# Level-1 patch gather in the tokenizer start-up: index layout, staging through DRAM, and the shared pixel memory

A Trainium2 kernel in raw Bass, reviewed for correctness before it was run.

## The reference

~~~python
import numpy as np
import jax
import jax.numpy as jnp
def _softmax(x, axis=-1):
    return jax.nn.softmax(x, axis=axis)
def _gelu(x):
    return jax.nn.gelu(x, approximate=True)
def _silu(x):
    return jax.nn.silu(x)
def _sigmoid(x):
    return jax.nn.sigmoid(x)
def _layernorm(x, axis=-1, eps=1e-05):
    m = jnp.mean(x, axis=axis, keepdims=True)
    v = jnp.var(x, axis=axis, keepdims=True)
    return (x - m) / jnp.sqrt(v + eps)
def _scatter_add(tgt, idx, src, axis=0):
    return tgt.at[idx].add(src)
def _segment_sum(src, seg, n):
    return jax.ops.segment_sum(src, seg, n)
kernel_name = 'mk_vit_tower_d1_tok_img768_r4_a4e7ed'
def setup_inputs(seed: int=0):
    np.random.seed(seed)
    _w = jnp.asarray
    def _rec_inputs():
        import jax
        import jax.numpy as jnp
        _rk = jax.random.key(seed)
        x = -0.000596345 + 1.00056 * jax.random.normal(jax.random.fold_in(_rk, 1), (16, 3, 64, 64), jnp.float32)
        return x
    x = _rec_inputs()
    def _L0_tok_setup():
        import jax, jax.numpy as jnp
        import numpy as np
        B = 16
        IMG = 64
        CH = 3
        EMBED = 64
        GP = 16
        PRE = [1, 2, 4]
        N_LEVELS = 3
        FUSED = EMBED * N_LEVELS
        def hilbert_flat_indices(n):
            t = np.arange(n * n, dtype=np.int64)
            x = np.zeros(n * n, dtype=np.int64)
            y = np.zeros(n * n, dtype=np.int64)
            s = 1
            while s < n:
                rx = 1 & t // 2
                ry = 1 & (t ^ rx)
                swap = ry == 0
                flip = swap & (rx == 1)
                x = np.where(flip, s - 1 - x, x)
                y = np.where(flip, s - 1 - y, y)
                x2 = np.where(swap, y, x)
                y2 = np.where(swap, x, y)
                x, y = (x2, y2)
                x = x + s * rx
                y = y + s * ry
                t = t // 4
                s *= 2
            return y * n + x
        def _level(x, idx, W, b, p, gp):
            Bsz, C, H, _ = x.shape
            h = H // p
            t = x.reshape(Bsz, C, h, p, h, p).transpose(0, 2, 4, 3, 5, 1).reshape(Bsz, h * h, p * p * C)
            t = t[:, idx]
            t = t.reshape(Bsz, h * h // gp, gp * p * p * C)
            return t @ W.T + b
        def _interp_linear(x, n_out):
            L = x.shape[1]
            pos = (jnp.arange(n_out, dtype=jnp.float32) + 0.5) * (L / n_out) - 0.5
            pos = jnp.clip(pos, 0.0, L - 1)
            i0 = jnp.floor(pos).astype(jnp.int32)
            i1 = jnp.minimum(i0 + 1, L - 1)
            w = (pos - i0).astype(x.dtype)
            return x[:, i0] * (1.0 - w)[None, :, None] + x[:, i1] * w[None, :, None]
        key = jax.random.key(seed)
        ks = jax.random.split(key, 9)
        inp = {'x': jax.random.normal(ks[0], (B, CH, IMG, IMG), jnp.float32)}
        for i, p in enumerate(PRE):
            din = CH * p * p * GP
            inp[f'W{i}'] = jax.random.normal(ks[1 + 2 * i], (EMBED, din), jnp.float32) * din ** (-0.5)
            inp[f'b{i}'] = jax.random.normal(ks[2 + 2 * i], (EMBED,), jnp.float32) * 0.02
        inp['Wf'] = jax.random.normal(ks[7], (FUSED, FUSED), jnp.float32) * FUSED ** (-0.5)
        inp['bf'] = jax.random.normal(ks[8], (FUSED,), jnp.float32) * 0.02
        for i, p in enumerate(PRE):
            inp[f'idx{i}'] = jnp.asarray(hilbert_flat_indices(IMG // p), jnp.int32)
        return inp
    _L0_tok_all = _L0_tok_setup()
    _L0_tok_in = {k: v for k, v in _L0_tok_all.items() if k in ('W0', 'b0', 'W1', 'b1', 'W2', 'b2', 'Wf', 'bf', 'idx0', 'idx1', 'idx2')}
    del _L0_tok_all
    def _L0_attn_setup():
        import jax, jax.numpy as jnp
        import numpy as np
        EMBED = 192
        HEADS = 12
        HEAD_DIM = EMBED // HEADS
        LN_EPS = 1e-05
        key = jax.random.key(seed)
        k1, k2, k3 = jax.random.split(key, 3)
        B, T = (2, 1024)
        x = jax.random.normal(k1, (B, T, EMBED), dtype=jnp.float32)
        w_qkv = jax.random.normal(k2, (EMBED, 3 * EMBED), dtype=jnp.float32) * EMBED ** (-0.5)
        w_out = jax.random.normal(k3, (EMBED, EMBED), dtype=jnp.float32) * EMBED ** (-0.5)
        b_out = jnp.zeros((EMBED,), dtype=jnp.float32)
        ln_g = jnp.ones((EMBED,), dtype=jnp.float32)
        ln_b = jnp.zeros((EMBED,), dtype=jnp.float32)
        return {'x': x, 'w_qkv': w_qkv, 'w_out': w_out, 'b_out': b_out, 'ln_g': ln_g, 'ln_b': ln_b}
    _L0_attn_all = _L0_attn_setup()
    _L0_attn_in = {k: v for k, v in _L0_attn_all.items() if k in ('w_qkv', 'w_out', 'b_out', 'ln_g', 'ln_b')}
    del _L0_attn_all
    def _L0_ffn_setup():
        import jax, jax.numpy as jnp
        import numpy as np
        D_MODEL = 192
        N_EXPERTS = 16
        TOP_K = 2
        D_FF = 4 * D_MODEL
        B, L = (4, 512)
        key = jax.random.key(seed)
        ks = jax.random.split(key, 6)
        s_in = 1.0 / np.sqrt(D_MODEL)
        s_ff = 1.0 / np.sqrt(D_FF)
        x = jax.random.normal(ks[0], (B, L, D_MODEL), dtype=jnp.float32)
        Wr = jax.random.uniform(ks[1], (N_EXPERTS, D_MODEL), jnp.float32, -s_in, s_in)
        W1 = jax.random.uniform(ks[2], (N_EXPERTS, D_MODEL, D_FF), jnp.float32, -s_in, s_in)
        b1 = jax.random.uniform(ks[3], (N_EXPERTS, D_FF), jnp.float32, -s_in, s_in)
        W2 = jax.random.uniform(ks[4], (N_EXPERTS, D_FF, D_MODEL), jnp.float32, -s_ff, s_ff)
        b2 = jax.random.uniform(ks[5], (N_EXPERTS, D_MODEL), jnp.float32, -s_ff, s_ff)
        return {'x': x, 'Wr': Wr, 'W1': W1, 'b1': b1, 'W2': W2, 'b2': b2}
    _L0_ffn_all = _L0_ffn_setup()
    _L0_ffn_in = {k: v for k, v in _L0_ffn_all.items() if k in ('Wr', 'W1', 'b1', 'W2', 'b2')}
    del _L0_ffn_all
    return {'x': x, 'L0_tok_W0': _L0_tok_in['W0'], 'L0_tok_b0': _L0_tok_in['b0'], 'L0_tok_W1': _L0_tok_in['W1'], 'L0_tok_b1': _L0_tok_in['b1'], 'L0_tok_W2': _L0_tok_in['W2'], 'L0_tok_b2': _L0_tok_in['b2'], 'L0_tok_Wf': _L0_tok_in['Wf'], 'L0_tok_bf': _L0_tok_in['bf'], 'L0_tok_idx0': _L0_tok_in['idx0'], 'L0_tok_idx1': _L0_tok_in['idx1'], 'L0_tok_idx2': _L0_tok_in['idx2'], 'L0_attn_w_qkv': _L0_attn_in['w_qkv'], 'L0_attn_w_out': _L0_attn_in['w_out'], 'L0_attn_b_out': _L0_attn_in['b_out'], 'L0_attn_ln_g': _L0_attn_in['ln_g'], 'L0_attn_ln_b': _L0_attn_in['ln_b'], 'L0_ffn_Wr': _L0_ffn_in['Wr'], 'L0_ffn_W1': _L0_ffn_in['W1'], 'L0_ffn_b1': _L0_ffn_in['b1'], 'L0_ffn_W2': _L0_ffn_in['W2'], 'L0_ffn_b2': _L0_ffn_in['b2']}
def reference(x, L0_tok_W0, L0_tok_b0, L0_tok_W1, L0_tok_b1, L0_tok_W2, L0_tok_b2, L0_tok_Wf, L0_tok_bf, L0_tok_idx0, L0_tok_idx1, L0_tok_idx2, L0_attn_w_qkv, L0_attn_w_out, L0_attn_b_out, L0_attn_ln_g, L0_attn_ln_b, L0_ffn_Wr, L0_ffn_W1, L0_ffn_b1, L0_ffn_W2, L0_ffn_b2):
    import jax
    import jax.numpy as jnp
    def _L0_tok_ref(x, W0, b0, W1, b1, W2, b2, Wf, bf, idx0, idx1, idx2):
        import jax, jax.numpy as jnp
        import numpy as np
        B = 16
        IMG = 64
        CH = 3
        EMBED = 64
        GP = 16
        PRE = [1, 2, 4]
        N_LEVELS = 3
        FUSED = EMBED * N_LEVELS
        def hilbert_flat_indices(n):
            t = np.arange(n * n, dtype=np.int64)
            x = np.zeros(n * n, dtype=np.int64)
            y = np.zeros(n * n, dtype=np.int64)
            s = 1
            while s < n:
                rx = 1 & t // 2
                ry = 1 & (t ^ rx)
                swap = ry == 0
                flip = swap & (rx == 1)
                x = np.where(flip, s - 1 - x, x)
                y = np.where(flip, s - 1 - y, y)
                x2 = np.where(swap, y, x)
                y2 = np.where(swap, x, y)
                x, y = (x2, y2)
                x = x + s * rx
                y = y + s * ry
                t = t // 4
                s *= 2
            return y * n + x
        def _level(x, idx, W, b, p, gp):
            Bsz, C, H, _ = x.shape
            h = H // p
            t = x.reshape(Bsz, C, h, p, h, p).transpose(0, 2, 4, 3, 5, 1).reshape(Bsz, h * h, p * p * C)
            t = t[:, idx]
            t = t.reshape(Bsz, h * h // gp, gp * p * p * C)
            return t @ W.T + b
        def _interp_linear(x, n_out):
            L = x.shape[1]
            pos = (jnp.arange(n_out, dtype=jnp.float32) + 0.5) * (L / n_out) - 0.5
            pos = jnp.clip(pos, 0.0, L - 1)
            i0 = jnp.floor(pos).astype(jnp.int32)
            i1 = jnp.minimum(i0 + 1, L - 1)
            w = (pos - i0).astype(x.dtype)
            return x[:, i0] * (1.0 - w)[None, :, None] + x[:, i1] * w[None, :, None]
        Ws = [(idx0, W0, b0, PRE[0]), (idx1, W1, b1, PRE[1]), (idx2, W2, b2, PRE[2])]
        outs = [_level(x, idx, W, b, p, GP) for idx, W, b, p in Ws]
        n_tokens = outs[0].shape[1]
        outs = [outs[0]] + [_interp_linear(o, n_tokens) for o in outs[1:]]
        y = jnp.concatenate(outs, axis=-1)
        return y @ Wf.T + bf
    def _L0_attn_ref(x, w_qkv, w_out, b_out, ln_g, ln_b):
        import jax, jax.numpy as jnp
        import numpy as np
        EMBED = 192
        HEADS = 12
        HEAD_DIM = EMBED // HEADS
        LN_EPS = 1e-05
        B, T, E = x.shape
        qkv = jnp.einsum('bte,ef->btf', x, w_qkv)
        q, k, v = jnp.split(qkv, 3, axis=-1)
        def split_heads(t):
            return t.reshape(B, T, HEADS, HEAD_DIM).transpose(0, 2, 1, 3)
        q, k, v = map(split_heads, (q, k, v))
        scores = jnp.einsum('bhtd,bhsd->bhts', q, k) / jnp.sqrt(jnp.float32(HEAD_DIM))
        attn = jax.nn.softmax(scores, axis=-1)
        out = jnp.einsum('bhts,bhsd->bhtd', attn, v)
        out = out.transpose(0, 2, 1, 3).reshape(B, T, E)
        y = jnp.einsum('bte,ef->btf', out, w_out) + b_out
        mu = jnp.mean(y, axis=-1, keepdims=True)
        var = jnp.var(y, axis=-1, keepdims=True)
        y = (y - mu) * jax.lax.rsqrt(var + LN_EPS) * ln_g + ln_b
        return y
    def _L0_ffn_ref(x, Wr, W1, b1, W2, b2):
        import jax, jax.numpy as jnp
        import numpy as np
        D_MODEL = 192
        N_EXPERTS = 16
        TOP_K = 2
        D_FF = 4 * D_MODEL
        B, L = (4, 512)
        logits = jnp.einsum('bld,ed->ble', x, Wr)
        probs = jax.nn.softmax(logits, axis=-1)
        top_p, top_idx = jax.lax.top_k(probs, TOP_K)
        gating = jnp.sum(jax.nn.one_hot(top_idx, N_EXPERTS, dtype=probs.dtype) * top_p[..., None], axis=-2)
        gate_e = jnp.moveaxis(gating, -1, 0)
        def step(y, params):
            W1e, b1e, W2e, b2e, ge = params
            h = jax.nn.gelu(jnp.einsum('bld,df->blf', x, W1e) + b1e, approximate=False)
            out = jnp.einsum('blf,fd->bld', h, W2e) + b2e
            return (y + ge[..., None] * out, None)
        y0 = jnp.zeros_like(x)
        y, _ = jax.lax.scan(step, y0, (W1, b1, W2, b2, gate_e))
        return x + y
    h = _L0_tok_ref(x, L0_tok_W0, L0_tok_b0, L0_tok_W1, L0_tok_b1, L0_tok_W2, L0_tok_b2, L0_tok_Wf, L0_tok_bf, L0_tok_idx0, L0_tok_idx1, L0_tok_idx2)
    h = h + _L0_attn_ref(_layernorm(h, axis=-1), L0_attn_w_qkv, L0_attn_w_out, L0_attn_b_out, L0_attn_ln_g, L0_attn_ln_b)
    h = h + _L0_ffn_ref(_layernorm(h, axis=-1), L0_ffn_Wr, L0_ffn_W1, L0_ffn_b1, L0_ffn_W2, L0_ffn_b2)
    return h
_drawn_inputs = setup_inputs
def setup_inputs(seed=0):
    import zlib
    import numpy as np
    out = dict(_drawn_inputs(seed))
    spreads = {'L0_attn_b_out': (0.0, 0.1), 'L0_attn_ln_g': (1.0, 0.2), 'L0_attn_ln_b': (0.0, 0.1)}
    factors = {'L0_ffn_Wr': 3.468,
     'L0_ffn_W1': 3.513,
     'L0_ffn_b1': 8.0,
     'L0_ffn_W2': 3.254,
     'L0_ffn_b2': 8.0}
    for name, (base, spread) in spreads.items():
        noise = np.random.default_rng([zlib.crc32(name.encode()), seed]).standard_normal(out[name].shape)
        drawn = base * np.exp(spread * noise) if base else spread * noise
        out[name] = jnp.asarray(drawn.astype(out[name].dtype))
    for name, factor in factors.items():
        out[name] = (out[name] * factor).astype(out[name].dtype)
    return out
~~~

## The kernel before

This version passed the check below.

Parts that the change does not touch are left out, as marked.

~~~python
import concourse.bass as bass
from concourse import mybir
from contextlib import ExitStack
def vit_tower(nc, x0, x1, x2, w0t, w1t, w2t, b012, wft, bf, idx0, idx1, idx2, w_qkv, w_out, b_out, ln_g, ln_b,
              wrt, ew1, eb1, ew2, eb2, c_ident, c_tri, c_interp1, c_interp2, c_iota, out):
    fp32, bf16, i32 = mybir.dt.float32, mybir.dt.bfloat16, mybir.dt.int32
    ALU, ACT, AX = mybir.AluOpType, mybir.ActivationFunctionType, mybir.AxisListType
    ds = bass.ds
    P = 128
    B, T, E = out.shape
    TT = T // P
    NT = B * TT
    GP = 16
    C0, C1, C2 = (a.shape[1] // B for a in (x0, x1, x2))
    T1, T2 = idx1.shape[0] // GP, idx2.shape[0] // GP
    EM = w0t.shape[1]
    KH = E // 2
    HD, HEADS = 16, E // 16
    U, HU = 4, HEADS // 4
    HH = HEADS // 2
    NPART = 3
    QPART, KPART = (0, 1, 2, 0, 1, 0), (0, 0, 0, 1, 1, 2)
    KS = len(QPART) * HD
    KM = KS + NPART
    NX1, NX2 = GP * C1 // KH, GP * C2 // KH
    NE, DM, FF = ew1.shape
    FC = FF // P
    TOPK = 2
    PAIRS = TOPK * NT
    NTILE = PAIRS + NE - 1
    CG = 8
    EPS = 1e-5
    SCALE = 1.0 / HD ** 0.5
    HILO = 512 // P
    x2_d = nc.dram_tensor("x2_rows", ((NT + 1) * P, E), fp32).ap()
    g2_d = nc.dram_tensor("level2_patches", (idx2.shape[0], x2.shape[1]), fp32).ap()
    qk_d = nc.dram_tensor("qk_parts", (2, 2, NPART, E, T), bf16).ap()
    acc_d = nc.dram_tensor("acc_rows", (NT * P + P, E), fp32).ap()
    ctx = ExitStack()
    with ctx:
        def sb(name, shape, dt=fp32):
            return ctx.enter_context(nc.sbuf_tensor(name, shape, dt))
        def ps(name, shape):
            return ctx.enter_context(nc.psum_tensor(name, shape, fp32))
        def sem(name):
            return ctx.enter_context(nc.semaphore(name))
        ident = sb("ident", [P, P])
        ident16 = sb("ident16", [P, P], bf16)
        tri = sb("tri", [P, P])
        ones = sb("ones", [P, P])
        mhalf = sb("mhalf", [P, TT])
        epsc = sb("epsc", [P, TT])
        bd = sb("bd", [P, P])
        rr = sb("rr", [P, T])
        bd2 = sb("bd2", [P, EM])
        rr2 = sb("rr2", [P, T])
        w1s = sb("w1s", [KH, NX1, EM])
        w2s = sb("w2s", [KH, NX2, EM])
        bias01 = sb("bias01", [P, 1])
        bias2 = sb("bias2", [EM, 1])
        wfa = sb("wfa", [P, E])
        wfb = sb("wfb", [EM + 1, E])
        wqkv = sb("wqkv", [KH, 2, 3 * E])
        wo = sb("wo", [KH, 2, E])
        wr = sb("wr", [KH, 2, NE])
        bout_b = sb("bout_b", [P, E])
        lng_b = sb("lng_b", [P, E])
        lnb_b = sb("lnb_b", [P, E])
        i0 = sb("i0", [P, TT, GP], i32)
        i1 = sb("i1", [T1, GP], i32)
        i2 = sb("i2", [P, T2 * GP // P], i32)
        n_shared, n_pixels = 17800, 6144
        shared = sb("shared", [P, n_shared])
        pixels = sb("pixels", [P, n_pixels])
        def carve(memory, size):
            at = [0]
            def part(shape, dt=fp32):
                n = 1
                for d in shape[1:]:
                    n *= d
                if dt == bf16:
                    n //= 2
                a = memory[0:shape[0], at[0]:at[0] + n]
                at[0] += n
                assert at[0] <= size
                if dt != fp32:
                    a = a.bitcast(dt)
                names = "abcd"[:len(shape) - 1]
                if len(shape) == 2:
                    return a
                return a.rearrange(f"p ({' '.join(names)}) -> p {' '.join(names)}",
                                   **dict(zip(names[1:], shape[2:])))
            return part
        early_pixels = carve(pixels, n_pixels)
        g2 = early_pixels([P, T2 * GP // P, B * C2])
        g1 = early_pixels([T1, GP, B * C1])
        g0 = early_pixels([P, TT, GP, B * C0])
        xs0 = sb("xs0", [P, TT, GP, C0])
        xs1 = sb("xs1", [T1, GP, C1])
        xs2 = [sb(f"xs2{p}", [T2, GP, C2]) for p in range(2)]
        x12T = sb("x12T", [KH, NX1 * T1 + NX2 * T2])
        y01 = sb("y01", [P, T])
        y2 = sb("y2", [EM + 1, T])
        hr = sb("hr", [P, NT, E])
        st1 = sb("st1", [P, TT, 6])
        mv1 = sb("mv1", [P, TT, 2])
        rs1 = sb("rs1", [P, TT])
        var1 = sb("var1", [P, TT])
        xn1 = sb("xn1", [P, TT, E])
        x1T = sb("x1T", [KH, 2, T])
        early = carve(shared, n_shared)
        qk = early([KH, 2, NPART, 2, T], bf16)
        qkr = [early([KH, 2 * T]) for which in range(2)]
        qs = [early([KM, HEADS, T], bf16) for p in range(2)]
        ks = [early([KM, HEADS, T], bf16) for p in range(2)]
        v = [sb(f"v{p}", [P, TT, HEADS, 2 * HD]) for p in range(2)]
        negmax = sb("negmax", [P, TT, HEADS])
        nmr = sb("nmr", [P, 2, TT, HH])
        nm = sb("nm", [P, 2, TT, NPART, HH], bf16)
        nmT = sb("nmT", [NPART * HH, 2, T], bf16)
        pT = [early([P, HU, 2 * T]) for p in range(2)]
        oT = sb("oT", [HU * 32, U, T])
        rden = sb("rden", [P, TT, HEADS])
        on = sb("on", [P, TT, HEADS, HD])
        onT = sb("onT", [KH, 2 * T])
        yb = sb("yb", [P, TT, E])
        st2 = sb("st2", [P, TT, 6])
        mv2 = sb("mv2", [P, TT, 2])
        rs2 = sb("rs2", [P, TT])
        var2 = sb("var2", [P, TT])
        yn = sb("yn", [P, TT, E])
        yg = sb("yg", [P, TT, E])
        yl = sb("yl", [P, TT, E])
        st3 = sb("st3", [P, TT, 6])
        mv3 = sb("mv3", [P, TT, 2])
        rs3 = sb("rs3", [P, TT])
        var3 = sb("var3", [P, TT])
        xrow = sb("xrow", [P, NT, E])
        x2T = sb("x2T", [KH, 2 * T])
        lg = sb("lg", [P, NT, NE])
        x2c = sb("x2c", [P, TT, E])
        padrow = sb("padrow", [P, E])
        tokid_i = sb("tokid_i", [P, NT], i32)
        padid_i = sb("padid_i", [P, 1], i32)
        late = carve(shared, n_shared)
        onehot = carve(pixels, n_pixels)
        iota = sb("iota", [P, P])
        r_mx = late([P, NT])
# ... lines 149 to 152 left out
        r_gate = [r_gates[:, k, :] for k in range(2)]
        r_eq = late([P, NT, NE])
        r_key = late([P, NT, NE])
        r_km = late([P, NT])
        r_hot = [late([P, NT, NE]) for k in range(2)]
        r_cnt = late([P, NT, NE])
        r_ta = [late([P, NT, NE]) for k in range(2)]
        r_sl = late([P, NT, NE])
        r_ci = late([P, NE], i32)
        r_ti = late([P, NE], i32)
        r_tn = late([P, NE])
        r_te = [late([P, NE]) for k in range(2)]
        r_base = late([P, NE])
        r_slf = late([P, TOPK, NT])
        r_sli = late([P, TOPK, NT], i32)
        r_hii = late([P, TOPK, NT], i32)
        r_hi = late([P, TOPK, NT])
        r_lo = late([P, TOPK, NT])
        r_id = late([P, TOPK, NT])
        r_pad = late([P, 1])
        oh_lo = [onehot([P, CG, P]) for p in range(2)]
        oh_hi = [onehot([P, CG, NTILE]) for p in range(2)]
        oh_v = [onehot([P, CG, 2, NTILE]) for p in range(2)]
        r_emp = late([P, NTILE])
        r_tt = late([P, NTILE, NE])
        r_tf = late([P, NTILE])
        tab = late([P, NTILE], i32)
        w1b = [late([KH + 1, 2, FF]) for p in range(2)]
        w2b = [late([P, FC, E]) for p in range(2)]
        b2b = [late([P, E]) for p in range(2)]
        xt = [late([P, E]) for p in range(2)]
        t_id = late([P, NTILE], i32)
        t_gate = late([P, NTILE])
        gid = [late([P, 1], i32) for p in range(2)]
        aid = [late([P, 1], i32) for p in range(2)]
        xtT = [late([KH + 1, 2, P]) for p in range(2)]
        hT = [late([P, FF]) for p in range(2)]
        ysum = [late([P, E]) for p in range(2)]
        yg8 = [late([P, E]) for p in range(2)]
        BK = ps("BK", [P, 8, 512])
        S, ST, M0, M1 = BK[:, 0:HU, :], BK[:, HU:2 * HU, :], BK[:, 6, :], BK[:, 7, :]
        H = [BK[:, 2 * p:2 * p + 2, :].rearrange("p b n -> p (b n)")[:, 0:FF] for p in range(2)]
        XT = [BK[:, 4 + p, :] for p in range(2)]
        Y = [BK[:, 6 + p, 0:E] for p in range(2)]
        names = ("ld_const ld_idx0 ld_idx1 ld_idx2 ga0 ga1 ga2 ld_w dve_init pool_init pool_zero ld_pad pool_xs "
                 "pe_xT pe_o12 pe_y pe_h pe_x1T pe_q pe_k pe_v pe_s pe_nmT pe_st pe_pv "
                 "pe_oT pe_onT pe_yat pe_x2T pe_lg act_xT act_o12 act_y act_x1T act_q act_k act_nmT act_exp "
                 "act_oT act_onT act_x2T dve_max dve_nmp dve_nm dve_on dve_rden dve_h dve_st1 dve_mv1 dve_x1 dve_q dve_k pool_q3 pool_k3 act_q2 act_k2 act_v "
                 "dve_yb dve_st2 dve_mv2 dve_yn dve_st3 dve_mv3 dve_x2 dve_lg pool_rs1 pool_rs2 pool_rs3 "
                 "ld_xs20 ld_xs21 st_g2 st_qk0 st_qk1 ld_qk0 ld_qk1 ld_mx0 ld_mx1 pool_var1 pool_var2 pool_var3 pool_ln pool_h2 pool_r st_acc "
                 "r_dve r_ls r_exp r_cnt pe_rank pe_tot r_id r_tab r_meta oh_hi oh_id oh_gate oh_pe st_x2 "
                 "m_x0 m_x1 m_wa0 m_wa1 m_wb0 m_wb1 m_b0 m_b1 m_tr m_xT m_s1 m_gelu m_s2 m_y m_yg m_add m_gid m_gid01 out_done").split()
        s = {n: sem(n) for n in names}
        N_QK = 16 * 2 * NPART
        n_const = 16 * 16
        block = ctx.enter_context(nc.Block())
        def over_images(eng, step):
            step(-2, 0, True, False, False, False, False)
            step(-1, 1, True, True, False, False, False)
            step(0, 0, True, True, True, False, False)
            step(1, 1, True, True, True, True, False)
            step(2, 0, True, True, True, True, True)
            with eng.Fori(1, B // 2 - 2) as k:
                step(2 * k + 1, 1, True, True, True, True, True)
                step(2 * k + 2, 0, True, True, True, True, True)
            step(B - 3, (B - 3) % 2, True, True, True, True, True)
            step(B - 2, (B - 2) % 2, False, True, True, True, True)
            step(B - 1, (B - 1) % 2, False, False, True, True, True)
            step(B, B % 2, False, False, False, True, True)
            step(B + 1, (B + 1) % 2, False, False, False, False, True)
        def apart(eng):
            eng.wait_ge(s["ld_const"], n_const)
        def more(n):
            return not isinstance(n, int) or n + 1 < B
        def half(i, p):
            return (i - p) // 2
        def wait_prev(eng, which, count):
            if not (isinstance(count, int) and count <= 0):
                eng.wait_ge(which, count)
        def moe_loads(sp):
            sp.wait_ge(s["r_tab"], 1)
            def expert(t):
                return sp.value_load(tab[0:1, ds(t, 1)], min_val=0, max_val=NE - 1)
            def first(t, p):
                e = expert(t)
                wait_prev(sp, s["m_s1"], t - 1)
                sp.dma_start(w1b[p][0:KH, :, :], ew1[ds(e, 1), :, :].rearrange("a (c p) f -> p (a c) f", p=KH)) \
                    .then_inc(s[f"m_wa{p}"], 16)
                sp.dma_start(w1b[p][KH:KH + 1, 1, :], eb1[ds(e, 1), :]).then_inc(s[f"m_wa{p}"], 16)
            def second(t, p):
                e = expert(t)
                wait_prev(sp, s["m_s2"], t - 1)
                sp.dma_start(w2b[p][:, :, :], ew2[ds(e, 1), :, :].rearrange("a (c p) d -> p (a c) d", p=P)) \
                    .then_inc(s[f"m_wb{p}"], 16)
                wait_prev(sp, s["m_y"], t - 1)
                sp.dma_start(b2b[p][:, :], eb2[ds(e, 1), :].rearrange("a d -> (a d)").partition_broadcast(P)) \
                    .then_inc(s[f"m_b{p}"], 16)
            first(0, 0)
            first(1, 1)
# ... lines 252 to 343 left out
        def moe_vector(dve):
# ... lines 345 to 351 left out
            V = nc.vector
# ... lines 353 to 379 left out
            while sh < NT:
                V.tensor_copy(r_ta[b][:, 0:sh, :], r_ta[a][:, 0:sh, :])
                then(V.tensor_tensor(r_ta[b][:, sh:NT, :], r_ta[a][:, sh:NT, :], r_ta[a][:, 0:NT - sh, :], ALU.add))
                a, b, sh = b, a, 2 * sh
            then(V.tensor_scalar(r_ci[:, :], r_ta[a][:, NT - 1, :], float(P - 1), None, ALU.add))
            then(V.tensor_scalar(r_ti[:, :], r_ci[:, :], P.bit_length() - 1, None, ALU.arith_shift_right))
            then(V.tensor_copy(r_tn[:, :], r_ti[:, :]))
            then(V.tensor_copy(r_te[0][:, :], r_tn[:, :]))
# ... lines 388 to 403 left out
            then(V.tensor_reduce(r_tf[:, :], r_tt[:, :, :], AX.X, ALU.add))
            V.tensor_scalar(tab[:, :], r_tf[:, :], float(NE - 1), None, ALU.min).then_inc(s["r_tab"], 1)
            then(V.tensor_copy(r_sli[:, :, :], r_slf[:, :, :]))
            then(V.tensor_scalar(r_hii[:, :, :], r_sli[:, :, :], P.bit_length() - 1, None, ALU.arith_shift_right))
            then(V.tensor_copy(r_hi[:, :, :], r_hii[:, :, :]))
            then(V.scalar_tensor_tensor(r_lo[:, :, :], r_hi[:, :, :], -float(P), r_slf[:, :, :], ALU.mult, ALU.add))
# ... lines 410 to 424 left out
            dve.wait_ge(s["oh_pe"], PAIRS // CG)
            then(V.tensor_scalar(r_emp[:, :], BK[:, 0, 0:NTILE], 0.0, None, ALU.is_equal))
            then(V.tensor_scalar(r_emp[:, :], r_emp[:, :], r_pad[:, 0:1], None, ALU.mult))
            V.tensor_copy(t_gate[:, :], BK[:, 0, NTILE:2 * NTILE])
            V.scalar_tensor_tensor(t_id[:, :], BK[:, 0, 0:NTILE], -1.0, r_emp[:, :], ALU.add, ALU.add) \
# ... lines 430 to 456 left out
        def moe_gpsimd(pool):
            gate = r_gates[:, :, :].rearrange("p k t -> p (k t)")
            for c in range(PAIRS // CG):
                pool.wait_ge(s["oh_hi"], c + 1)
                if c >= 2:
                    pool.wait_ge(s["oh_pe"], c - 1)
                nc.gpsimd.tensor_tensor(oh_v[c % 2][:, :, 1, :], oh_hi[c % 2][:, :, :],
                                        gate[:, c * CG:(c + 1) * CG].unsqueeze(2).to_broadcast([P, CG, NTILE]),
                                        ALU.mult).then_inc(s["oh_gate"], 1)
            pool.wait_ge(s["r_meta"], 1)
            pool.wait_ge(s["ld_pad"], 32)
            pool.wait_ge(s["st_x2"], 16)
            pool.wait_ge(s["st_acc"], 16)
            def rows(t, p):
                apart(pool)
                wait_prev(pool, s["m_tr"], t - 1)
                if isinstance(t, int) and t < 2:
                    nc.gpsimd.tensor_copy(gid[p][:, :], t_id[:, ds(t, 1)]).then_inc(s["m_gid01"], 1)
                    pool.wait_ge(s["m_gid01"], t + 1)
                else:
                    nc.gpsimd.tensor_copy(gid[p][:, :], t_id[:, ds(t, 1)]).then_inc(s["m_gid"], 1)
                    apart(pool)
                    pool.wait_ge(s["m_gid"], t - 1)
                nc.gpsimd.indirect_dma_start(xt[p][:, :], None, x2_d,
                                             bass.IndirectOffsetOnAxis(gid[p][:, :], 0)).then_inc(s[f"m_x{p}"], 16)
            def add(t, k, p):
                pool.wait_ge(s["m_y"], t + 1)
                wait_prev(pool, s["m_add"], 16 * t)
                nc.gpsimd.tensor_copy(aid[p][:, :], t_id[:, ds(t, 1)])
                nc.gpsimd.tensor_tensor(yg8[p][:, :], ysum[p][:, :], t_gate[:, ds(t, 1)].to_broadcast([P, E]),
                                        ALU.mult).then_inc(s["m_yg"], 1)
                apart(pool)
                pool.wait_ge(s["m_yg"], t + 1)
                nc.gpsimd.indirect_dma_start(acc_d, bass.IndirectOffsetOnAxis(aid[p][:, :], 0),
                                             yg8[p][:, :], None, compute_op=ALU.add).then_inc(s["m_add"], 16)
            for t in range(3):
                rows(t, t % 2)
            for t in range(2):
                rows(t + 3, (t + 3) % 2)
                add(t, t // 2, t % 2)
            with pool.Fori(1, (NTILE - 3) // 2) as k:
                rows(2 * k + 3, 1)
                add(2 * k, k, 0)
                rows(2 * k + 4, 0)
                add(2 * k + 1, k, 1)
            for t in range(NTILE - 3, NTILE):
                add(t, t // 2, t % 2)
        @block.sync
        def _(sp):
            sp.dma_start(i0[:, :, :], idx0.rearrange("(c p g) -> p c g", c=TT, g=GP)).then_inc(s["ld_idx0"], 16)
            sp.dma_start(i2[:, :], idx2.rearrange("(p c) -> p c", p=P)).then_inc(s["ld_idx2"], 16)
            sp.dma_start(i1[:, :], idx1.rearrange("(p g) -> p g", g=GP)).then_inc(s["ld_idx1"], 16)
            consts = [
                (ident[:, :], c_ident), (tri[:, :], c_tri), (iota[:, :], c_iota),
                (w1s[:, :, :], w1t.rearrange("(c p) e -> p c e", p=KH)),
                (w2s[:, :, :], w2t.rearrange("(c p) e -> p c e", p=KH)),
                (bias01[:, :], b012[0:P, :]), (bias2[:, :], b012[P:P + EM, :]),
                (wfa[:, :], wft[0:P, :]), (wfb[0:EM, :], wft[P:E, :]), (wfb[EM:EM + 1, :], bf),
                (wqkv[:, :, :], w_qkv.rearrange("(c p) n -> p c n", p=KH)),
                (wo[:, :, :], w_out.rearrange("(c p) n -> p c n", p=KH)),
                (wr[:, :, :], wrt.rearrange("(c p) n -> p c n", p=KH)),
                (bout_b[:, :], b_out.partition_broadcast(P)), (lng_b[:, :], ln_g.partition_broadcast(P)),
                (lnb_b[:, :], ln_b.partition_broadcast(P)),
            ]
            for dst, src in consts:
                sp.dma_start(dst, src).then_inc(s["ld_const"], 16)
            sp.wait_ge(s["dve_init"], 1)
            for dst, src in ((bd[0:GP * C0, 0:EM], w0t), (rr[P - T1:P, :], c_interp1), (rr2[0:T2, :], c_interp2)):
                sp.dma_start(dst, src).then_inc(s["ld_w"], 16)
            sp.wait_ge(s["pool_init"], 3)
            sp.dma_start(x2_d[NT * P:NT * P + P, :], padrow[:, :]).then_inc(s["ld_pad"], 16)
            sp.dma_start(acc_d[NT * P:NT * P + P, :], padrow[:, :]).then_inc(s["ld_pad"], 16)
            def a_mx(i, p, v):
                sp.wait_ge(s["act_nmT"], 2 * i + v + 1)
                sp.dma_start(qs[p][KS:KM, v * HH:(v + 1) * HH, :], nmT[:, v, :]).then_inc(s[f"ld_mx{v}"], 16)
            def st_qk(n, p, which):
                apart(sp)
                sp.wait_ge(s["pool_k3" if which else "pool_q3"], n + 1)
                sp.dma_start(qk_d[p, which].rearrange("b (c r) t -> r b c t", r=KH), qk[:, which, :, :, :]) \
                    .then_inc(s[f"st_qk{p}"], 16)
            def ld_qk(p, m, which):
                sp.wait_ge(s[f"st_qk{p}"], 32 * m + 16 * which + 16)
                at, src = 0, qk_d[p, which]
                for kb in range(NPART):
                    nq = NPART - kb
                    dst = (ks if which else qs)[p][at * HD:(at + nq) * HD, :, :]
                    part = (src[kb:kb + 1].to_broadcast([nq, E, T]) if which else src[0:nq])
                    sp.dma_start(dst, part.rearrange("b (d h) t -> b d h t", d=HD)).then_inc(s[f"ld_qk{p}"], 16)
                    at += nq
            def f_xs2(n, p):
                wait_prev(sp, s["pe_xT"], n - 1)
                sp.dma_start(xs2[p][:, :, :], g2_d.rearrange("(t g) (b c) -> b t g c", g=GP, c=C2)[ds(n, 1)]
                             .rearrange("a t g c -> (a t) g c")).then_inc(s[f"ld_xs2{p}"], 16)
            def step(i, p, ta, tb, att, clo, fin):
                n, q = i + 1, 1 - p
                if att:
                    a_mx(i, p, 0)
                if tb:
                    m = half(n, q)
                    st_qk(n, q, 0)
                    ld_qk(q, m, 0)
                    st_qk(n, q, 1)
                if att:
                    a_mx(i, p, 1)
                if tb:
                    ld_qk(q, m, 1)
                if att:
                    sp.wait_ge(s["pe_st"], U * i + U)
                if ta and more(i + 2):
                    f_xs2(i + 3, q)
            sp.wait_ge(s["ga2"], 16 * (T2 * GP // P))
            sp.dma_start(g2_d.rearrange("(p c) n -> p c n", p=P), g2[:, :, :]).then_inc(s["st_g2"], 16)
            sp.wait_ge(s["st_g2"], 16)
            f_xs2(0, 0)
            over_images(sp, step)
            sp.wait_ge(s["pool_r"], B)
            sp.dma_start(x2_d[0:NT * P, :].rearrange("(t p) e -> p t e", p=P), xrow[:, :, :]).then_inc(s["st_x2"], 16)
            sp.dma_start(acc_d[0:NT * P, :].rearrange("(t p) e -> p t e", p=P), hr[:, :, :]).then_inc(s["st_acc"], 16)
            moe_loads(sp)
        @block.tensor
        def _(pe):
            pe.wait_ge(s["ld_const"], n_const)
            pe.wait_ge(s["ld_w"], 48)
            pe.wait_ge(s["dve_init"], 3)
            def transpose(dst, src, n):
                return nc.tensor.matmul(dst, src, ident[0:n, 0:n], start=True, stop=True, is_transpose=True)
            def f_xT(n, p):
                for c in range(TT):
                    transpose(M0[0:GP * C0, c * P:(c + 1) * P], xs0[:, c, :, :].rearrange("p g c -> p (g c)"), P)
                f = xs1[:, :, :].rearrange("p g c -> p (g c)")
                for c in range(NX1):
                    transpose(M0[0:KH, T + c * T1:T + (c + 1) * T1], f[:, c * KH:(c + 1) * KH], T1)
                f = xs2[p][:, :, :].rearrange("p g c -> p (g c)")
                at = T + NX1 * T1
                for c in range(NX2):
                    last = transpose(M0[0:KH, at + c * T2:at + (c + 1) * T2], f[:, c * KH:(c + 1) * KH], T2)
                last.then_inc(s["pe_xT"], 1)
            def f_o12(n):
                pe.wait_ge(s["act_xT"], n + 1)
                for c in range(NX1):
                    nc.tensor.matmul(M0[P - T1:P, 0:EM], x12T[:, c * T1:(c + 1) * T1], w1s[:, c, :],
                                     start=(c == 0), stop=(c == NX1 - 1))
                at = NX1 * T1
                for c in range(NX2):
                    last = nc.tensor.matmul(M0[0:T2, EM:2 * EM], x12T[:, at + c * T2:at + (c + 1) * T2],
                                            w2s[:, c, :], start=(c == 0), stop=(c == NX2 - 1))
                last.then_inc(s["pe_o12"], 1)
            def f_y(n):
                pe.wait_ge(s["act_o12"], n + 1)
                nc.tensor.matmul(M0[:, 0:T], bd[:, :], rr[:, :], start=True, stop=True)
                nc.tensor.matmul(M0[0:EM, T:2 * T], bd2[:, :], rr2[:, :], start=True, stop=True) \
                    .then_inc(s["pe_y"], 1)
            def f_h(n):
                pe.wait_ge(s["act_y"], n + 1)
                for c in range(TT):
                    o = M0[:, c * E:(c + 1) * E]
                    nc.tensor.matmul(o, y01[:, c * P:(c + 1) * P], wfa[:, :], start=True, stop=False)
                    last = nc.tensor.matmul(o, y2[:, c * P:(c + 1) * P], wfb[:, :], start=False, stop=True)
                last.then_inc(s["pe_h"], 1)
            def f_x1T(n):
                pe.wait_ge(s["dve_x1"], n + 1)
                for c in range(2):
                    for t in range(TT):
# ... lines 620 to 790 left out
        def _(act):
            act.wait_ge(s["ld_const"], n_const)
            def f_xT(n):
                act.wait_ge(s["pe_xT"], n + 1)
                wait_prev(act, s["pe_y"], n)
                nc.scalar.activation(rr[0:GP * C0, :], M0[0:GP * C0, 0:T], ACT.Copy)
                nc.scalar.activation(x12T[:, :], M0[0:KH, T:2 * T], ACT.Copy).then_inc(s["act_xT"], 1)
            def f_o12(n):
                act.wait_ge(s["pe_o12"], n + 1)
                nc.scalar.activation(bd[P - T1:P, EM:2 * EM], M0[P - T1:P, 0:EM], ACT.Copy)
                nc.scalar.activation(bd2[0:T2, :], M0[0:T2, EM:2 * EM], ACT.Copy) \
                    .then_inc(s["act_o12"], 1)
# ... lines 803 to 891 left out
        def _(dve):
# ... lines 893 to 974 left out
            def b_yn(j):
                dve.wait_ge(s["pool_rs2"], j + 1)
                wait_prev(dve, s["pool_h2"], j)
                normalize(lambda t: yn[:, t, :], lambda t: yb[:, t, :], mv2, rs2).then_inc(s["dve_yn"], 1)
            def b_stats(j):
                apart(dve)
                dve.wait_ge(s["pool_h2"], j + 1)
                wait_prev(dve, s["pool_rs3"], j)
                norm_stats(lambda t: hr[:, ds(TT * j + t, 1), :].rearrange("p a e -> p (a e)"),
                           st3, mv3, s["dve_st3"], s["dve_mv3"], j)
            def b_x2(j):
                dve.wait_ge(s["pool_rs3"], j + 1)
                wait_prev(dve, s["pool_r"], j)
                wait_prev(dve, s["pe_x2T"], j)
                normalize(lambda t: x2c[:, t, :], lambda t: hr[:, ds(TT * j + t, 1), :].rearrange("p a e -> p (a e)"),
# ... lines 990 to 1001 left out
                    a_max(i, 1)
                if clo:
                    b_on(j, 1)
                if att:
                    a_nm(i, 0)
                if tb:
                    f_qk(n, 0, SCALE, s["act_q"], s["dve_q"])
                if att:
                    a_max(i, 2)
                if tb:
                    f_qk(n, 1, 1.0, s["act_k"], s["dve_k"])
                if att:
                    a_max(i, 3)
                if clo:
                    b_yb(j)
                if att:
                    a_nm(i, 1)
                if clo:
                    b_yst(j)
                if fin:
                    b_x2(j2)
                if clo:
                    b_yn(j)
                if ta:
                    f_h(n2)
                if fin:
                    b_lg(j2)
                if ta:
                    f_hst(n2)
                if clo:
                    b_stats(j)
                if ta:
                    f_x1(n2)
            over_images(dve, step)
            moe_vector(dve)
        @block.gpsimd
        def _(pool):
            nc.gpsimd.memset(mhalf[:, :], -0.5)
            nc.gpsimd.memset(epsc[:, :], EPS)
            nc.gpsimd.memset(padrow[:, :], 0.0).then_inc(s["pool_init"], 1)
            pool.wait_ge(s["pool_init"], 1)
            nc.gpsimd.iota(padid_i[:, :], [[0, 1]], base=NT * P + 1, channel_multiplier=1) \
                .then_inc(s["pool_init"], 1)
            nc.gpsimd.iota(tokid_i[:, :], [[P, NT]], base=1, channel_multiplier=1).then_inc(s["pool_init"], 1)
            pool.wait_ge(s["ld_idx2"], 16)
            for c in range(T2 * GP // P):
                nc.gpsimd.indirect_dma_start(g2[:, c, :], None, x2,
                                             bass.IndirectOffsetOnAxis(i2[:, c:c + 1], 0)).then_inc(s["ga2"], 16)
            pool.wait_ge(s["ld_idx1"], 16)
            for g in range(GP):
                nc.gpsimd.indirect_dma_start(g1[:, g, :], None, x1,
                                             bass.IndirectOffsetOnAxis(i1[:, g:g + 1], 0)).then_inc(s["ga1"], 16)
            pool.wait_ge(s["ld_idx0"], 16)
            for c in range(TT):
                for g in range(GP):
                    nc.gpsimd.indirect_dma_start(g0[:, c, g, :], None, x0,
                                                 bass.IndirectOffsetOnAxis(i0[:, c, g:g + 1], 0)) \
                        .then_inc(s["ga0"], 16)
            for k, n in (("ga1", GP), ("ga0", TT * GP)):
                pool.wait_ge(s[k], 16 * n)
            def f_xs(n):
                wait_prev(pool, s["pe_xT"], n)
                nc.gpsimd.tensor_copy(xs1[:, :, :], g1[:, :, ds(n * C1, C1)])
                nc.gpsimd.tensor_copy(xs0[:, :, :, :].rearrange("p t g c -> p (t g) c"),
                                      g0[:, :, :, ds(n * C0, C0)].rearrange("p t g c -> p (t g) c")) \
                    .then_inc(s["pool_xs"], 1)
            def rsqrt(rs, mv, var, ready, free, added, done, n):
                pool.wait_ge(ready, n + 1)
                wait_prev(pool, free, n)
                nc.gpsimd.tensor_tensor(var[:, :], mv[:, :, 1], epsc[:, :], ALU.add).then_inc(added, 1)
                pool.wait_ge(added, n + 1)
                nc.gpsimd.tensor_tensor(rs[:, :], var[:, :], mhalf[:, :], ALU.pow).then_inc(done, 1)
            def f_qk3(n, which, ready, done):
                pool.wait_ge(ready, n + 1)
                nc.gpsimd.tensor_tensor(qk[:, which, 2, :, :].rearrange("p h t -> p (h t)"), qkr[which][:, :],
                                        qk[:, which, 1, :, :].rearrange("p h t -> p (h t)"),
                                        ALU.subtract).then_inc(done, 1)
            def step(i, p, ta, tb, att, clo, fin):
                n2, n, j, j2 = i + 2, i + 1, i - 1, i - 2
                if tb:
                    f_qk3(n, 0, s["act_q2"], s["pool_q3"])
                    f_qk3(n, 1, s["act_k2"], s["pool_k3"])
                if clo:
                    hj = hr[:, ds(TT * j, TT), :]
                    rsqrt(rs2, mv2, var2, s["dve_mv2"], s["dve_yn"], s["pool_var2"], s["pool_rs2"], j)
                    pool.wait_ge(s["dve_yn"], j + 1)
                    nc.gpsimd.tensor_tensor(yg[:, :, :], yn[:, :, :], lng_b[:, :].unsqueeze(1).to_broadcast([P, TT, E]),
                                            ALU.mult).then_inc(s["pool_ln"], 1)
                    pool.wait_ge(s["pool_ln"], 2 * j + 1)
                    nc.gpsimd.tensor_tensor(yl[:, :, :], yg[:, :, :], lnb_b[:, :].unsqueeze(1).to_broadcast([P, TT, E]),
                                            ALU.add).then_inc(s["pool_ln"], 1)
                    pool.wait_ge(s["pool_ln"], 2 * j + 2)
                    nc.gpsimd.tensor_tensor(hj, hj, yl[:, :, :], ALU.add).then_inc(s["pool_h2"], 1)
                    apart(pool)
                    pool.wait_ge(s["pool_h2"], j + 1)
                if fin:
                    hj2 = hr[:, ds(TT * j2, TT), :]
                    pool.wait_ge(s["dve_x2"], j2 + 1)
                    nc.gpsimd.tensor_copy(xrow[:, ds(TT * j2, TT), :], x2c[:, :, :])
                    nc.gpsimd.tensor_tensor(hj2, hj2, x2c[:, :, :], ALU.add).then_inc(s["pool_r"], 1)
                if ta:
                    rsqrt(rs1, mv1, var1, s["dve_mv1"], s["dve_x1"], s["pool_var1"], s["pool_rs1"], n2)
                if clo:
                    rsqrt(rs3, mv3, var3, s["dve_mv3"], s["dve_x2"], s["pool_var3"], s["pool_rs3"], j)
                if ta and more(n2):
                    f_xs(n2 + 1)
            f_xs(0)
            over_images(pool, step)
            moe_gpsimd(pool)
# ... lines 1111 to 1121 left out
def kernel(**inputs):
# ... lines 1123 to 1128 left out
    B, C, H, _ = x.shape
    T, P = 256, 128
# ... lines 1131 to 1137 left out
    arrays = {
        "x0": patches(1), "x1": patches(2), "x2": patches(4),
        "w0t": a[k + "W0"].T, "w1t": a[k + "W1"].T, "w2t": a[k + "W2"].T,
        "b012": np.concatenate([a[k + "b0"], a[k + "b1"], a[k + "b2"]])[:, None],
        "wft": a[k + "Wf"].T, "bf": a[k + "bf"][None, :],
        "idx0": a[k + "idx0"], "idx1": a[k + "idx1"], "idx2": a[k + "idx2"],
        "w_qkv": w_qkv, "w_out": a["L0_attn_w_out"], "b_out": a["L0_attn_b_out"],
        "ln_g": a["L0_attn_ln_g"], "ln_b": a["L0_attn_ln_b"], "wrt": a["L0_ffn_Wr"].T,
        "ew1": a["L0_ffn_W1"], "eb1": a["L0_ffn_b1"], "ew2": a["L0_ffn_W2"], "eb2": a["L0_ffn_b2"],
        "c_ident": np.eye(P, dtype=np.float32), "c_tri": np.triu(np.ones((P, P), np.float32), 1),
        "c_interp1": _interpolation(a[k + "idx1"].size // 16, T),
        "c_interp2": _interpolation(a[k + "idx2"].size // 16, T),
        "c_iota": np.tile(np.arange(P, dtype=np.float32), (P, 1)),
# ... lines 1151 to 1153 left out
    args = [nc.dram_tensor(n, v.shape, mybir.dt.from_np(v.dtype), kind="ExternalInput").ap()
            for n, v in arrays.items()]
    args.append(nc.dram_tensor("out", (B, T, 192), mybir.dt.float32, kind="ExternalOutput").ap())
# ... lines 1157 to 1160 left out
~~~

## The change

The level-1 patch rows were gathered with sixteen indirect DMAs of 64 partitions each. The new version gathers them with eight indirect DMAs that use all 128 partitions, writes the rows to a DRAM scratch tensor, and reads them back in the 64-partition token layout that `f_xs` expects. The read-back reuses the memory of the finished gather buffers `g2` and `g1r`, so the `pixels` arena shrinks to what the later one-hot buffers need.

~~~diff
--- before.py
+++ after.py
@@ -32,8 +32,9 @@
     EPS = 1e-5
     SCALE = 1.0 / HD ** 0.5
     HILO = 512 // P
     x2_d = nc.dram_tensor("x2_rows", ((NT + 1) * P, E), fp32).ap()
+    g1_d = nc.dram_tensor("level1_patches", (idx1.shape[0], x1.shape[1]), fp32).ap()
     g2_d = nc.dram_tensor("level2_patches", (idx2.shape[0], x2.shape[1]), fp32).ap()
     qk_d = nc.dram_tensor("qk_parts", (2, 2, NPART, E, T), bf16).ap()
     acc_d = nc.dram_tensor("acc_rows", (NT * P + P, E), fp32).ap()
     ctx = ExitStack()
@@ -66,11 +67,11 @@
         bout_b = sb("bout_b", [P, E])
         lng_b = sb("lng_b", [P, E])
         lnb_b = sb("lnb_b", [P, E])
         i0 = sb("i0", [P, TT, GP], i32)
-        i1 = sb("i1", [T1, GP], i32)
+        i1 = sb("i1", [P, T1 * GP // P], i32)
         i2 = sb("i2", [P, T2 * GP // P], i32)
-        n_shared, n_pixels = 17800, 6144
+        n_shared, n_pixels = 17800, 5840
         shared = sb("shared", [P, n_shared])
         pixels = sb("pixels", [P, n_pixels])
         def carve(memory, size):
             at = [0]
@@ -92,10 +93,11 @@
                                    **dict(zip(names[1:], shape[2:])))
             return part
         early_pixels = carve(pixels, n_pixels)
         g2 = early_pixels([P, T2 * GP // P, B * C2])
-        g1 = early_pixels([T1, GP, B * C1])
+        g1r = early_pixels([P, T1 * GP // P, B * C1])
         g0 = early_pixels([P, TT, GP, B * C0])
+        g1 = carve(pixels, n_pixels)([T1, GP, B * C1])
         xs0 = sb("xs0", [P, TT, GP, C0])
         xs1 = sb("xs1", [T1, GP, C1])
         xs2 = [sb(f"xs2{p}", [T2, GP, C2]) for p in range(2)]
         x12T = sb("x12T", [KH, NX1 * T1 + NX2 * T2])
@@ -198,9 +200,9 @@
                  "pe_xT pe_o12 pe_y pe_h pe_x1T pe_q pe_k pe_v pe_s pe_nmT pe_st pe_pv "
                  "pe_oT pe_onT pe_yat pe_x2T pe_lg act_xT act_o12 act_y act_x1T act_q act_k act_nmT act_exp "
                  "act_oT act_onT act_x2T dve_max dve_nmp dve_nm dve_on dve_rden dve_h dve_st1 dve_mv1 dve_x1 dve_q dve_k pool_q3 pool_k3 act_q2 act_k2 act_v "
                  "dve_yb dve_st2 dve_mv2 dve_yn dve_st3 dve_mv3 dve_x2 dve_lg pool_rs1 pool_rs2 pool_rs3 "
-                 "ld_xs20 ld_xs21 st_g2 st_qk0 st_qk1 ld_qk0 ld_qk1 ld_mx0 ld_mx1 pool_var1 pool_var2 pool_var3 pool_ln pool_h2 pool_r st_acc "
+                 "ld_xs20 ld_xs21 st_g2 st_g1 ld_g1 st_qk0 st_qk1 ld_qk0 ld_qk1 ld_mx0 ld_mx1 pool_var1 pool_var2 pool_var3 pool_ln pool_h2 pool_r st_acc "
                  "r_dve r_ls r_exp r_cnt pe_rank pe_tot r_id r_tab r_meta oh_hi oh_id oh_gate oh_pe st_x2 "
                  "m_x0 m_x1 m_wa0 m_wa1 m_wb0 m_wb1 m_b0 m_b1 m_tr m_xT m_s1 m_gelu m_s2 m_y m_yg m_add m_gid m_gid01 out_done").split()
         s = {n: sem(n) for n in names}
         N_QK = 16 * 2 * NPART
@@ -504,9 +506,9 @@
         @block.sync
         def _(sp):
             sp.dma_start(i0[:, :, :], idx0.rearrange("(c p g) -> p c g", c=TT, g=GP)).then_inc(s["ld_idx0"], 16)
             sp.dma_start(i2[:, :], idx2.rearrange("(p c) -> p c", p=P)).then_inc(s["ld_idx2"], 16)
-            sp.dma_start(i1[:, :], idx1.rearrange("(p g) -> p g", g=GP)).then_inc(s["ld_idx1"], 16)
+            sp.dma_start(i1[:, :], idx1.rearrange("(p c) -> p c", p=P)).then_inc(s["ld_idx1"], 16)
             consts = [
                 (ident[:, :], c_ident), (tri[:, :], c_tri), (iota[:, :], c_iota),
                 (w1s[:, :, :], w1t.rearrange("(c p) e -> p c e", p=KH)),
                 (w2s[:, :, :], w2t.rearrange("(c p) e -> p c e", p=KH)),
@@ -565,9 +567,13 @@
                 if ta and more(i + 2):
                     f_xs2(i + 3, q)
             sp.wait_ge(s["ga2"], 16 * (T2 * GP // P))
             sp.dma_start(g2_d.rearrange("(p c) n -> p c n", p=P), g2[:, :, :]).then_inc(s["st_g2"], 16)
+            sp.wait_ge(s["ga1"], 16 * (T1 * GP // P))
+            sp.dma_start(g1_d.rearrange("(p c) n -> p c n", p=P), g1r[:, :, :]).then_inc(s["st_g1"], 16)
             sp.wait_ge(s["st_g2"], 16)
+            sp.wait_ge(s["st_g1"], 16)
+            sp.dma_start(g1[:, :, :], g1_d.rearrange("(t g) n -> t g n", g=GP)).then_inc(s["ld_g1"], 16)
             f_xs2(0, 0)
             over_images(sp, step)
             sp.wait_ge(s["pool_r"], B)
             sp.dma_start(x2_d[0:NT * P, :].rearrange("(t p) e -> p t e", p=P), xrow[:, :, :]).then_inc(s["st_x2"], 16)
@@ -1047,19 +1053,19 @@
             for c in range(T2 * GP // P):
                 nc.gpsimd.indirect_dma_start(g2[:, c, :], None, x2,
                                              bass.IndirectOffsetOnAxis(i2[:, c:c + 1], 0)).then_inc(s["ga2"], 16)
             pool.wait_ge(s["ld_idx1"], 16)
-            for g in range(GP):
-                nc.gpsimd.indirect_dma_start(g1[:, g, :], None, x1,
-                                             bass.IndirectOffsetOnAxis(i1[:, g:g + 1], 0)).then_inc(s["ga1"], 16)
+            for c in range(T1 * GP // P):
+                nc.gpsimd.indirect_dma_start(g1r[:, c, :], None, x1,
+                                             bass.IndirectOffsetOnAxis(i1[:, c:c + 1], 0)).then_inc(s["ga1"], 16)
             pool.wait_ge(s["ld_idx0"], 16)
             for c in range(TT):
                 for g in range(GP):
                     nc.gpsimd.indirect_dma_start(g0[:, c, g, :], None, x0,
                                                  bass.IndirectOffsetOnAxis(i0[:, c, g:g + 1], 0)) \
                         .then_inc(s["ga0"], 16)
-            for k, n in (("ga1", GP), ("ga0", TT * GP)):
-                pool.wait_ge(s[k], 16 * n)
+            pool.wait_ge(s["ga0"], 16 * TT * GP)
+            pool.wait_ge(s["ld_g1"], 16)
             def f_xs(n):
                 wait_prev(pool, s["pe_xT"], n)
                 nc.gpsimd.tensor_copy(xs1[:, :, :], g1[:, :, ds(n * C1, C1)])
                 nc.gpsimd.tensor_copy(xs0[:, :, :, :].rearrange("p t g c -> p (t g) c"),
~~~

## The check

The check is the build for the chip, then a run in the instruction-level simulator with its race detector on. The run must end, and the outputs must be finite and agree with the reference within bounds. The ways it can end:

A. it passes
B. a data race: two accesses to the same memory (SBUF, PSUM or DRAM) that nothing orders, a PSUM bank conflict among them
C. a semaphore race: a wait that different increments can meet, or an increment or clear that is not ordered with a wait and can change what the wait sees
D. deadlock or hang: instructions wait on each other for ever, whether the build finds the cycle, the simulator stops, or the run times out
E. NaN or inf turns up in an output or on the way
F. wrong values: finite, but they differ from the reference by more than the check allows
G. a read of memory that was never written or still holds another tile's data, or an access out of bounds
H. the build refuses the kernel: no space, an operand or instruction that the hardware rules do not allow, or a check of the builder such as low-precision accumulation
I. the chip stops the program with an error

## The review, before the run

**Overlap in `pixels` (most risk).** With B=16, C1=12, C2=48, T1=64 and T2=16, the floats per partition are as follows.
- `g2` is 2·768 = 1536, at [0,1536).
- `g1r` is 8·192 = 1536, at [1536,3072).
- `g0` is 2·16·48 = 1536, at [3072,4608).
- `g1` comes from a fresh `carve` and takes 16·192 = 3072 floats, at [0,3072) on partitions 0–63.

So `g1` lies exactly over `g2` and `g1r` and does not reach `g0`. The `ld_g1` DMA must therefore follow the gathers into both buffers and the stores out of both.

Sync waits `ga2` ≥ 32 before the `g2` store and `ga1` ≥ 128 before the `g1r` store. It then waits `st_g2` ≥ 16 and `st_g1` ≥ 16 before issuing `sp.dma_start(g1[:, :, :], ...)`. Every earlier write and read of those bytes is covered. `g0` gathers may still be in flight, but they are disjoint.

**DRAM round trip.** `g1_d` is written by the `st_g1` DMA and read by the `ld_g1` DMA on the same queue. The Trainium skill's "DMA: Bandwidth & Descriptors" says that queue order alone does not order such a pair. The wait on the full `st_g1` count does. The `g2_d` read in `f_xs2(0, 0)` still follows the `st_g2` wait.

**Layout.** `i1[p,c]` holds `idx1[8p+c]`, so `g1r[p,c]` is `x1[idx1[8p+c]]`. The store `"(p c) n -> p c n"` puts it in row 8p+c. The load `"(t g) n -> t g n"` gives `g1[t,g] = x1[idx1[16t+g]]`, which is what the old gather produced. All of `g1r` is written before the store, and all 64×3072 of `g1` is written by the load. Dtypes stay fp32 and int32.

**Semaphores.** `ga1` gets 8·16 = 128, and the only visible wait is for 128. `st_g1` and `ld_g1` each have one DMA of 16 and one wait for 16. `ga0` gets 32·16 = 512, and Pool waits for 512. No wait asks for a partial count of several DMAs in flight. The list grows from about 117 names to 119, against the 256 on the core, of which some are reserved.

**Pool's read of `g1`.** Pool no longer waits `ga1`; it waits `ld_g1` ≥ 16 before `f_xs(0)`. `ld_g1` follows `ga1` through Sync, so the read is ordered.

**Deadlock.** Pool issues all gathers before it waits on `ld_g1`. Sync loads the indices first, and the `pool_init` increments it needs precede Pool's gathers. Sync's path to `ld_g1` needs only `ga2`, `ga1` and its own stores. There is no cycle.

**Later reuse as one-hot memory.** `oh_lo` takes 2048, `oh_hi` 2·8·79 = 1264 and `oh_v` 2·8·2·79 = 2528. The sum is 5840, exactly the new `n_pixels`, and `assert at[0] <= size` admits equality. `g0` now also meets `oh_hi` over [3072,3312). Its last reader is the `f_xs` copy that increments `pool_xs`, many stages before `moe_vector`. The old `g1` already met `oh_lo` and `oh_hi` under the same ordering.

The `st_g1` read of partitions 64–127 is ordered before the one-hot writes through Sync's wait and the later `ld_xs2` chain. The old `st_g2` read relied on the same path.

**Build.** The arena and `i1` both shrink. The new gathers have the same 128-partition form as `g2[:, c, :]`. `g1_d` is 1024×192, which matches both views.

**Numerics.** The path only copies data, so the values are unchanged.

**Least trust.** The `g1` alias over `g2`/`g1r` deserves the least trust, followed by the exact fit of 5840 if an unshown line also carves from `onehot`. The visible waits close the first. The second is closed for every carve that is shown.

A 93%, B 2%, C 1%, D 1%, E 0.5%, F 1%, G 0.5%, H 0.8%, I 0.2%.

Forecast: A.

## The result

The version passed the check.

## Which parts matter

Each of these was run through the same check:

- the change without its part at lines 508 to 508 (from `sp.dma_start(i1[:, :], idx1.rearrange("(p g) -> p g", g=GP)).then_inc(`) of the kernel before: passed the check
- the change without its part at lines 569 to 570 (from `sp.wait_ge(s["st_g2"], 16)`) of the kernel before: deadlocked ("DeadlockException: Deadlock detected! / simulate(): machine quiescent with 61 timeline(s) still parked — deadlock: /   core 0 I-2515: parked on SemWait { wait: SyncWait { sync_type: semaphore, id: 113, ant_name: Some("pe_xT"), wait_mode: sem_ge_imm, wait_value: Some(1), wait_reg: None }, receive_overhead_ns: 8 }")
- the change without its part at lines 1051 to 1061 (from `for g in range(GP):`) of the kernel before: was refused by the build ("AssertionError: indirect_dma_start: the index AP has 128 indices, but the out AP has 64 partitions, and the two must be equal. The chip ignores the index AP's length: it uses one index per partition of the out AP, from partition 0 of the index tile onward. On trn2, extra indices went unused and missing ones came from the index tile's next partitions. Slice both APs to the same number of partitions. /   line 1163, in kernel: vit_tower(nc, *args) /   line 1043, in vit_tower: @block.gpsimd")

## Why

**What the runs decide.** The full version passes, race detector included.

**The alias.** `g1 = carve(pixels, n_pixels)([T1, GP, B * C1])` starts a new carve at float 0 and takes 16·192 = 3072 floats on 64 partitions. `g2` holds [0,1536) and `g1r` holds [1536,3072), so on partitions 0–63 `g1` covers both, and it ends where `g0` begins. Sync orders this in four steps:
- It waits for the gathers with `sp.wait_ge(s["ga2"], 16 * (T2 * GP // P))` and `sp.wait_ge(s["ga1"], 16 * (T1 * GP // P))`, which are 32 and 128. The loops supply 2·16 and 8·16.
- It issues each of the two stores to DRAM right after the wait for its own gather.
- It waits for each store's full 16.
- Only then does it load `g1`.

Without `sp.wait_ge(s["st_g1"], 16)` the load could read `g1_d` and overwrite `g1r` while the store was still running. The Trainium skill's page "DMA: Bandwidth & Descriptors" says that sharing a queue does not order such a pair and that the full completion count does. This slip alone was not run.

Carving `g1` from `early_pixels` instead would need 4608 + 3072 = 7680 floats against 5840, and the build would stop, at `assert at[0] <= size` if not at the slice before it (not run).

**The hand-over to Pool.** In code order, Pool's `pool.wait_ge(s["ld_g1"], 16)` stands after all its gathers and before `f_xs(0)`. The only increment of `ld_g1` is Sync's load, which stands after the store waits and before `f_xs2(0, 0)`. Sync's path there needs `dve_init`, as it did before the change, and `pool_init`, `ga1` and `ga2`, which Pool raises before its wait, so the change adds no cycle.

The run without the part at lines 569 to 570 deadlocked. Nothing then raises `ld_g1`, so Pool's wait never ends, and the image pipeline starves. The one parked wait printed, `pe_xT` at 1, fits a downstream victim. In the lines shown, Pool's `f_xs(1)`, Sync's `f_xs2(2, ...)` and ScalarE's first `f_xT` ask for that value. Pool is held earlier at `ld_g1`, and Sync is held earlier in `st_qk` at `pool_q3`, so ScalarE's wait is the likely one, though the text does not name the engine.

**The gather form.** `i1` and `g1r` must change together with the gather. With the old Pool code left in, the build refused it: "the index AP has 128 indices, but the out AP has 64 partitions". The new loop pairs `g1r[:, c, :]` with `i1[:, c:c + 1]`, 128 against 128.

**The layout.** `i1[p,c]` is `idx1[8p+c]`, and the store places that row at 8p+c. The load gives `g1[t,g]` row 16t+g, which is the old content.

The run that kept the old index load passed. The likely reason is that its [64,16] source and the [128,8] tile both hold 1024 elements, walked in the same flat order, so every element lands in the same place. That line is therefore not what makes the values right. The pass shows only the outcome, so the reason is an inference.

**The later arena.** The one-hot buffers take 2048 + 1264 + 2528 = 5840 floats, exactly `n_pixels`. One float less would not have held them (not run).

**Not settled.** No run removed a single wait, so how each one would show its absence is unknown. The order between the last reads of the pixel buffers and the one-hot writes lies partly in lines left out. The passing race detector is the evidence for it.

## On a chip

The pass leaves open whether the DRAM round trip behaves the same on silicon. By the skill's DMA page the full-count waits on `ga1`, `st_g1` and `ld_g1` are the kind of ordering a chip needs here. Nothing shown tells whether a chip accepts the old mismatched index load as the simulator did, or whether eight gathers plus the round trip are faster than sixteen gathers.

## The review in hindsight

The forecast was right. The deciding step was to turn the fresh `carve` into offsets. It found that `g1` lies "exactly over `g2` and `g1r` and does not reach `g0`", and it then matched each hazard to one of Sync's four waits with real counts (32, 128, 16, 16). The deadlock paragraph also found that what Sync's path to `ld_g1` needs from Pool comes before Pool's wait, though it did not name `dve_init`, which Sync also waits for.

One small gap is that the reuse paragraph names `g0` meeting `oh_hi` over [3072,3312). It leaves out that `oh_v` begins at 3312, so the rest of `g0`, up to 4608, meets `oh_v`. The old `g1`, at [1536,4608), also reached `oh_v`. The same ordering argument covers both, so the conclusion stands.

The layout paragraph did not notice that the old and new index loads have the same flat order, which the run with the old line suggests.

## What to carry to other kernels

When a buffer is laid over others in the same arena, write out the offsets. Then check that every earlier write and read of those bytes, DMA stores included, is waited for at full count before the first new write. A DMA that reads what another DMA wrote is not ordered by sharing its queue: wait for the first one's full completion semaphore before issuing it. When a consumer's wait moves to a new semaphore, confirm that its increment exists and can be reached without anything that stands after the consumer's wait. When an indirect gather changes shape, change the index tile and the destination together, because their partition counts must be equal.
